# A change to a kernel

A Trainium2 kernel in raw Bass. Each change is traced through the code before it is run; then its result is given, and at the end why.

## The inputs

From the reference program:

~~~python
kernel_name = 'mk_metaformer_d2_conv_nhwc768_r4_8c67d3'
~~~

The reference program's inputs, by name, type and shape:

~~~text
x: float32 [1, 16, 16, 192]
L0_conv_w_qkv: float32 [192, 576]
L0_conv_b_qkv: float32 [576]
L0_conv_w_o: float32 [192, 192]
L0_conv_b_o: float32 [192]
L0_conv_rel_pos_h: float32 [31, 16]
L0_conv_rel_pos_w: float32 [31, 16]
L0_ffn_router_W: float32 [8, 192]
L0_ffn_gate_W_0: float32 [432, 192]
L0_ffn_gate_W_1: float32 [528, 192]
L0_ffn_gate_W_2: float32 [624, 192]
L0_ffn_gate_W_3: float32 [752, 192]
L0_ffn_gate_W_4: float32 [896, 192]
L0_ffn_gate_W_5: float32 [1088, 192]
L0_ffn_gate_W_6: float32 [1312, 192]
L0_ffn_gate_W_7: float32 [1584, 192]
L0_ffn_up_W_0: float32 [432, 192]
L0_ffn_up_W_1: float32 [528, 192]
L0_ffn_up_W_2: float32 [624, 192]
L0_ffn_up_W_3: float32 [752, 192]
L0_ffn_up_W_4: float32 [896, 192]
L0_ffn_up_W_5: float32 [1088, 192]
L0_ffn_up_W_6: float32 [1312, 192]
L0_ffn_up_W_7: float32 [1584, 192]
L0_ffn_down_W_0: float32 [192, 432]
L0_ffn_down_W_1: float32 [192, 528]
L0_ffn_down_W_2: float32 [192, 624]
L0_ffn_down_W_3: float32 [192, 752]
L0_ffn_down_W_4: float32 [192, 896]
L0_ffn_down_W_5: float32 [192, 1088]
L0_ffn_down_W_6: float32 [192, 1312]
L0_ffn_down_W_7: float32 [192, 1584]
L1_conv_qkv_w: float32 [576, 192]
L1_conv_qkv_b: float32 [576]
L1_conv_proj_w: float32 [192, 192]
L1_conv_proj_b: float32 [192]
L1_ffn_gate_w: float32 [8, 192]
L1_ffn_gate_b: float32 [8]
L1_ffn_w1: float32 [8, 768, 192]
L1_ffn_b1: float32 [8, 768]
L1_ffn_w2: float32 [8, 192, 768]
L1_ffn_b2: float32 [8, 192]
~~~

## The kernel

This version passes the check below. Parts that the changes do not touch are left out, as marked.

~~~python
from contextlib import ExitStack
import concourse.bass as bass
import numpy as np
from concourse import mybir
P = 128
F32 = mybir.dt.float32
F32R = mybir.dt.float32r
BF16 = mybir.dt.bfloat16
ALU = mybir.AluOpType
ACT = mybir.ActivationFunctionType
AX_X = mybir.AxisListType.X
TOK = 256
TT = TOK // P
GRID = 16
C = 192
CL = C - P
HEADS = 12
HD = C // HEADS
SLOT = 32
HB = P // SLOT
HG = HEADS // HB
QK = HG * P
# ... lines 23 to 31 left out
REL = 2 * GRID - 1
REL_W = GRID - 1 + P
E = 8
# ... lines 35 to 42 left out
UNIT = 32
# ... lines 44 to 50 left out
HALF = C // 2
W_Q, W_K, W_V = 0, QK, 2 * QK
W_END = 2 * QK + C
L_QK, L_V = 0, QK
L_END = QK + C
M_ROUTER = C
M_END = C + E
B_V, B_O, B_GATE = 0, C, 2 * C
B_END = B_GATE + E
# ... lines 60 to 66 stand in the diff
                      bias1_in, bias1_slots, bias2_in, out):
    with ExitStack() as ctx:
        def sb(name, shape, dtype=F32):
            return ctx.enter_context(nc.sbuf_tensor(name, [P] + shape, dtype))
# ... lines 71 to 73 left out
        att_hi = sb("att_hi", [W_END])
        att_lo = sb("att_lo", [L_END])
        att_mid = sb("att_mid", [2, M_END])
        par = sb("par", [2, B_END])
        rel_t = sb("rel_t", [2, REL_W])
# ... lines 79 to 81 left out
        small = const[:, 3 * P:C_QK]
        bias_qk = const[:, C_QK:CONST_W].rearrange("p (l g) -> p l g", l=2)
        ones = sb("ones", [P])
# ... lines 85 to 94 left out
        xn = sb("xn", [TT, C + CL])
        xnT = sb("xnT", [2, TOK])
        stats = sb("stats", [TT, 6])
        mean_var = sb("mean_var", [TT, 2])
        var_eps = sb("var_eps", [TT])
        rstd = sb("rstd", [TT])
        parts = sb("parts", [6, HG, TOK], F32R)
        q_low, q_parts, k_hi, k_lo, rel_hi, rel_lo = (parts[:, i] for i in range(6))
        rel_t_hi, rel_t_lo = (part.rearrange("p g t -> p (g t)")[:, 0:2 * REL_W].rearrange("p (a c) -> p a c", a=2)
                              for part in (rel_hi, rel_lo))
        scratch = sb("scratch", [SCRATCH])
        used = [0]
        def carve(n):
            used[0] += n
            return scratch[:, used[0] - n:used[0]]
        o_slot, kT, relT = (carve(HG * TOK).rearrange("p (g t) -> p g t", g=HG) for _ in range(3))
        v1 = sb("v1", [TT, HEADS, SLOT])
# ... lines 112 to 120 left out
        chosen = parts[:].rearrange("p a g t -> p (a g t)")[:, 0:TT * E * SLOTS].rearrange("p (t e s) -> p t e s", t=TT, e=E)
        xn_parts = parts[:].rearrange("p a g t -> p (a g t)")[:, TT * E * SLOTS:TT * E * SLOTS + 2 * TT * (C + CL)]
# ... lines 123 to 159 left out
        job_chosen = parts[:].rearrange("p a g t -> p (a g t)")[:, TT * E * SLOTS + 2 * TT * (C + CL):][:, 0:JOBS * TT * SLOTS].rearrange(
# ... lines 161 to 180 left out
        bank = [ctx.enter_context(nc.psum_tensor(f"bank{i}", [P, BANK], F32)) for i in range(8)]
# ... lines 182 to 184 left out
        v_landed, mid_landed = sem("v_landed"), sem("mid_landed")
# ... lines 186 to 191 left out
        xnT_psum, xnT_act, xnT_vec = sem("xnT_psum"), sem("xnT_act"), sem("xnT_vec")
        q_psum, k_psum, v_psum, rel_psum = sem("q_psum"), sem("k_psum"), sem("v_psum"), sem("rel_psum")
        biases_set, table_hi, table_lo = sem("biases_set"), sem("table_hi"), sem("table_lo")
        q_rounded, q_split = sem("q_rounded"), sem("q_split")
        k_ready, k_rounded, k_split, v_ready = sem("k_ready"), sem("k_rounded"), sem("k_split"), sem("v_ready")
        rel_half, rel_ready, rel_rounded, rel_split = sem("rel_half"), sem("rel_ready"), sem("rel_rounded"), sem("rel_split")
# ... lines 198 to 235 left out
        first_step = [[next(n for n, step in enumerate(ss) if step[0] == e) for e in range(ss[-1][0] + 1)] + [len(ss)]
                      for ss in steps_of_layer]
        tiles_of = (TILES0, [TILES1] * E)
        stream_of = [[[(i, b) for i, e in enumerate(part[layer]) for b in range(tiles_of[layer][e])] for part in (WIDE, NARROW)]
# ... lines 240 to 253 left out
        def pieces_of(layer, q, m):
            pieces = []
            for col, (i, b) in enumerate(blocks_of(layer, q, m)):
# ... lines 257 to 261 left out
        def finished_in(layer, part, m):
            return [i for i, b in blocks_of(layer, 0 if part == 0 else UNITS, m)
                    if b + 1 == tiles_of[layer][(WIDE, NARROW)[part][layer][i]]]
        def combined_at(layer, i):
            m = max(m for part in range(2) for m in range(MACROS[layer]) if i in finished_in(layer, part, m))
# ... lines 267 to 271 left out
        def y_bank_of(layer, i):
            return bank[5 + (i % 2 if layer == 0 else 0)]
        WEIGHTED_ORDER = [(0, 0), (1, 0), (0, 1), (0, 2), (1, 3), (0, 3), (0, 4), (0, 5)]
# ... lines 275 to 281 stand in the diff
            act = n // 2 if layer == 1 else 0
            return n - act, act
        def wait_hidden(eng, layer, sems, n):
# ... lines 285 to 340 left out
        def steps_of(layer, e):
            return range(first_step[layer][e], first_step[layer][e + 1])
        def turned_by_act(n):
# ... lines 344 to 349 stand in the diff
        def wait_probsT(eng, n):
            if turned_by_act(n):
                eng.wait_ge(probsT_act, (n + 1) // 3)
# ... lines 353 to 356 left out
        def _(sp):
# ... lines 358 to 362 left out
            sp.dma_start(att_mid[0:HALF], weights_mid[0]).then_inc(mid_landed, 16)
# ... lines 364 to 368 left out
            sp.dma_start(att_hi[:], weights_hi[1]).then_inc(att_landed[1], 16)
            sp.dma_start(att_lo[:], weights_lo[1]).then_inc(att_landed[1], 16)
            sp.dma_start(att_mid[0:HALF], weights_mid[1]).then_inc(mid_landed, 16)
# ... lines 372 to 388 left out
        def _(pool):
            nc.gpsimd.memset(v1[:, :, :, HD:HD + 1], 1.0).then_inc(ones_set, 1)
            nc.gpsimd.memset(v1[:, :, :, HD + 1:SLOT], 0.0).then_inc(ones_set, 1)
            nc.gpsimd.memset(ones[:], 1.0).then_inc(ones_set, 1)
            nc.gpsimd.memset(minus_half[:], -0.5).then_inc(half_set, 1)
            pool.wait_ge(half_set, 1)
            for n in range(4):
                layer = n // 2
# ... lines 397 to 402 stand in the diff
                    nc.gpsimd.tensor_tensor(rel_t_lo[:], rel_t[:], rel_t_hi[:].bitcast(F32), ALU.subtract).then_inc(table_lo, 1)
                    pool.wait_ge(onehot_landed, 16)
                    nc.gpsimd.tensor_copy(onehot_r[:], onehot[:]).then_inc(ones_set, 1)
                    nc.gpsimd.tensor_copy(ones_b[:], ones[:]).then_inc(ones_set, 1)
                    pool.wait_ge(const_landed, 16)
                    nc.gpsimd.tensor_copy(upper_b[:], upper).then_inc(ones_set, 1)
                if n % 2 == 0:
                    for g in range(HG):
                        pool.wait_ge(k_ready, HG * layer + g + 1)
# ... lines 412 to 421 stand in the diff
                        nc.gpsimd.tensor_tensor(xn_lo[:, t], xn[:, t], xn_hi[:, t].bitcast(F32), ALU.subtract).then_inc(xn_split, 1)
                    if layer == 0:
                        pool.wait_ge(xn_split, TT)
                        pool.wait_ge(xnT_psum, 2)
                        nc.gpsimd.tensor_tensor(acc, x[:], acc, ALU.add).then_inc(acc_ready, 1)
# ... lines 427 to 433 left out
                    for part, i in WEIGHTED_ORDER:
                        e = (WIDE, NARROW)[part][layer][i]
                        for t in range(TT):
                            if part == 0:
# ... lines 438 to 440 left out
                            nc.gpsimd.tensor_scalar(to, of, place[:, t, e:e + 1], gate[:, t, e:e + 1],
                                                    ALU.is_equal, ALU.mult).then_inc(weighted_ready, 1)
        @block.scalar
        def _(act):
            def norm_T(n):
                act.wait_ge(xnT_psum, n + 1)
                rows = P if n % 2 == 0 else HALF
                nc.scalar.copy(xnT[0:rows, 0, :], bank[6][0:rows, 0:TOK]).then_inc(xnT_act, 1)
# ... lines 449 to 455 left out
            def load_table(func):
                nc.scalar.activation(table_of[0:1, :], ones[0:1, 0:1], func)
            def copy_o(layer, g):
                act.wait_ge(o_psum, layer * HG + g + 1)
                nc.scalar.copy(o_slot[:, g, :], bank[6 + g % 2][:, 0:TOK]).then_inc(o_copied, 1)
            def copy_turned(layer, m):
                sems = main[layer]
                act.wait_ge(sems["hT_psum"], (layer + 1) * m + 1)
                if layer == 0:
                    n = len(blocks_of(0, 0, m))
                    nc.scalar.copy(hT[:, 0:n].rearrange("p b s -> p (b s)"), bank[7][:, 0:n * P]).then_inc(sems["hT_act"], 1)
# ... lines 467 to 496 left out
            nc.scalar.dma_start(att_hi[:, 0:W_V], weights_hi[0][:, 0:W_V]).then_inc(att_landed[0], 16)
            nc.scalar.dma_start(att_lo[:, 0:L_V], weights_lo[0][:, 0:L_V]).then_inc(att_landed[0], 16)
            nc.scalar.dma_start(att_hi[:, W_V:W_END], weights_hi[0][:, W_V:W_END]).then_inc(v_landed, 16)
            nc.scalar.dma_start(att_lo[:, L_V:L_END], weights_lo[0][:, L_V:L_END]).then_inc(v_landed, 16)
            act.wait_ge(ones_set, 3)
            load_table(ACT.Exp)
            for layer in range(2):
                scale_x(2 * layer)
                norm_T(2 * layer)
                act.wait_ge(const_landed, 16)
# ... lines 507 to 525 stand in the diff
                        act.wait_ge(max_ready, head + 1)
                        if head >= HB:
                            act.wait_ge(probsT_psum, head - HB + 1)
                        if h == 0 and layer == 0:
# ... lines 530 to 535 left out
                    if h >= 2 and turned_by_act(layer * HEADS + h - 2):
# ... lines 537 to 539 left out
                        nc.scalar.copy(probsT[:, head % TRING], bank[4 + head % 2][:]).then_inc(probsT_act, 1)
# ... lines 541 to 544 left out
                nc.scalar.copy(oT[0:HALF, 0, :], bank[7][0:HALF, 0:TOK]).then_inc(oT_ready, 1)
                act.wait_ge(oT_psum, 2 * layer + 2)
                nc.scalar.copy(oT[0:HALF, 1, :], bank[2][0:HALF, 0:TOK]).then_inc(oT_ready, 1)
# ... lines 548 to 556 left out
                for batch in range(2):
                    act.wait_ge(xe_psum, 4 * layer + 2 * batch + 1)
                    nc.scalar.copy(xe_hi[:, 4 * batch:4 * batch + 4], bank[2 * batch][:, 0:4 * SLOTS].rearrange("p (e s) -> p e s", e=4)).then_inc(xe_act, 1)
# ... lines 560 to 573 left out
        def _(dve):
# ... lines 575 to 583 left out
            def norm(n):
# ... lines 585 to 595 left out
                nc.vector.tensor_scalar(var_eps[:], mean_var[:, :, 1], LN_EPS[n], None, ALU.add).then_inc(stats_ready, 1)
                if n % 2 == 1:
                    dve.wait_ge(xnT_psum, n + 1)
                    nc.vector.tensor_copy(xnT[0:HALF, 1, :], bank[7][0:HALF, 0:TOK]).then_inc(xnT_vec, 1)
                    dve.wait_ge(rstd_ready, n + 1)
                    nc.vector.scalar_tensor_tensor(shift[:], mean_var[:, :, 0], -1.0, rstd[:], ALU.mult, ALU.mult).then_inc(shift_ready, 1)
                else:
                    dve.wait_ge(rstd_ready, n + 1)
                    nc.vector.scalar_tensor_tensor(shift[:, 1:2], mean_var[:, 1, 0:1], -1.0, rstd[:, 1:2], ALU.mult, ALU.mult).then_inc(shift_ready, 1)
                    nc.vector.tensor_scalar(xn[:, 0, 0:P], x[:, 0, 0:P], mean_var[:, 0, 0:1], rstd[:, 0:1],
                                            ALU.subtract, ALU.mult)
                    nc.vector.tensor_scalar(xn[:, 0, P:2 * P].rearrange("p (a c) -> p a c", a=2),
                                            x[:, 0, P:C].unsqueeze(1).to_broadcast([P, 2, CL]), mean_var[:, 0, 0:1], rstd[:, 0:1],
                                            ALU.subtract, ALU.mult).then_inc(xn_turned, 1)
                    dve.wait_ge(xnT_psum, n + 1)
                    nc.vector.tensor_copy(xnT[:, 1, :], bank[7][:, 0:TOK]).then_inc(xnT_vec, 1)
# ... lines 612 to 624 stand in the diff
                    nc.vector.tensor_tensor(v1[:, t, :, 0:HD], bank[6 + t][:, 0:C].rearrange("p (h d) -> p h d", d=HD),
                                            par[:, layer, B_V:B_V + C].rearrange("p (h d) -> p h d", d=HD), ALU.add).then_inc(v_ready, 1)
                step(nc.vector.tensor_scalar(router_mean[:], bank[7][:, TOK:TOK + E], -1.0 / C, None, ALU.mult))
# ... lines 628 to 642 stand in the diff
                        nc.vector.tensor_reduce(neg_max[:, h, :], bank[h % HB][:].rearrange("p (t k) -> p t k", t=TT),
                                                AX_X, ALU.max, negate=True).then_inc(max_ready, 1)
                    if h >= 2 and not turned_by_act(layer * HEADS + h - 2):
# ... lines 646 to 649 left out
                def normalise(part, heads):
                    dve.wait_ge(o_turned, 2 * layer + part + 1)
                    n = heads.stop - heads.start
                    for t in range(TT):
                        o = bank[t][:, 0:QK].rearrange("p (h d) -> p h d", d=SLOT)[:, heads]
                        step(nc.vector.reciprocal(o_sum[:, t, heads], o[:, :, HD]))
                        nc.vector.tensor_tensor(o_tok[:, t, HD * heads.start:HD * heads.stop].rearrange("p (h d) -> p h d", d=HD), o[:, :, 0:HD],
                                                o_sum[:, t, heads].unsqueeze(2).to_broadcast([P, n, HD]), ALU.mult).then_inc(o_ready, 1)
                normalise(0, slice(0, 2 * HB))
                for t in range(TT):
                    step(nc.vector.tensor_tensor(x[:, t, :], x[:, t, :], par[:, layer, B_O:B_O + C], ALU.add))
                normalise(1, slice(2 * HB, HEADS))
                dve.wait_ge(proj_psum, layer + 1)
                for t in range(TT):
                    nc.vector.tensor_tensor(x[:, t, :], x[:, t, :], bank[4][:, t * C:(t + 1) * C], ALU.add).then_inc(x_added, 1)
# ... lines 665 to 668 left out
            def route(layer):
# ... lines 670 to 675 left out
                both(lambda t: nc.vector.scalar_tensor_tensor(logit[:, t], bank[5][:, t * E:(t + 1) * E], rstd[:, t:t + 1],
                                                              par[:, layer, B_GATE:B_GATE + E], ALU.mult, ALU.add))
# ... lines 678 to 680 left out
                numbers = small[:, 4:4 + E].unsqueeze(1).to_broadcast([P, TT, E])
# ... lines 682 to 684 left out
                nc.vector.tensor_scalar(neg_top, largest[:, :, 0], -1.0, None, ALU.mult).then_inc(logit_ready, 1)
                dve.wait_ge(vec_step, last)
                nc.vector.tensor_tensor(mask[:], picks[:], second[:], ALU.add).then_inc(picked, 1)
                round_xn(layer)
                dve.wait_ge(place_psum, layer + 1)
                nc.vector.scalar_tensor_tensor(place[:], bank[4][:, 0:TT * E].rearrange("p (t e) -> p t e", e=E), 1.0, mask[:],
                                               ALU.add, ALU.mult).then_inc(place_ready, 1)
                dve.wait_ge(place_ready, layer + 1)
            def gates(layer):
                dve.wait_ge(exp_ready, TT * (layer + 1))
                if layer == 0:
                    step(nc.vector.reciprocal(total, total))
                    step(nc.vector.tensor_tensor(gate[:], ex[:], mask[:], ALU.mult))
                else:
                    step(nc.vector.tensor_tensor(gate[:], ex[:], mask[:], ALU.mult))
                    step(nc.vector.tensor_reduce(red[:, 4], gate[:], AX_X, ALU.add))
                    step(nc.vector.reciprocal(total, red[:, 4]))
                nc.vector.tensor_tensor(gate[:], gate[:], total.unsqueeze(2).to_broadcast([P, TT, E]), ALU.mult).then_inc(gate_ready, 1)
# ... lines 703 to 710 left out
            def copy_sums(layer, m):
                sems = main[layer]
                for part, ready, rows in ((0, "wide_ready", slice(0, SLOTS)), (1, "narrow_ready", slice(SLOTS, P))):
                    for i in finished_in(layer, part, m):
# ... lines 715 to 718 left out
            def main_macros(layer, ms):
                sems = main[layer]
                for m in ms:
# ... lines 722 to 725 left out
                    if layer == 0:
                        n = columns_of(0, m)
                        dve.wait_ge(sems["silu_ready"], m + 1)
                        nc.vector.tensor_tensor(gated[:, 0:n], gated[:, 0:n], first_bank(m, 1)[:, 0:n], ALU.mult).then_inc(sems["h_ready"], 1)
                    else:
                        dve.wait_ge(sems["first_psum"], m + 1)
                        for half in range(2):
                            cols = slice(half * HALF1, (half + 1) * HALF1)
                            nc.vector.tensor_tensor(gated[:, cols], first_bank(m, half)[:, 0:HALF1], bias1_of[:, m, cols], ALU.add).then_inc(sems["h_ready"], 1)
# ... lines 735 to 755 left out
            def stream(layer, sems, ns):
                for n in ns:
# ... lines 758 to 762 left out
                    if layer == 0:
                        nc.vector.tensor_tensor(hidden[0:m, n % RING, 0], silu_g[0:m, n % 2, :], up_bank(n)[0:m, 1], ALU.mult).then_inc(sems["hidden_vec"], 1)
                    elif not hidden_by_act(layer, n):
                        for u in range(2):
                            ins = nc.vector.tensor_scalar(hidden[:, n % RING, u], up_bank(n)[:, u], job_bias_of(e, u, t), 0.0, ALU.add, ALU.max)
# ... lines 768 to 789 left out
            def place_jobs():
# ... lines 791 to 799 left out
                step(nc.vector.tensor_reduce(job_bias, product, AX_X, ALU.add))
            def pick_job(k):
                for t in range(TT):
                    nc.vector.tensor_scalar(job_chosen[:, k, t], places, job_place[:, t, k:k + 1], None, ALU.is_equal).then_inc(job_picked, 1)
                    nc.vector.tensor_scalar(job_weighted[:, k, t], places, job_place[:, t, k:k + 1], job_gate[:, t, k:k + 1],
                                            ALU.is_equal, ALU.mult).then_inc(job_picked, 1)
            def copy_tokens(done, tokens, new_hi, new_lo):
                hi, lo = tokens
                nc.vector.tensor_copy(hi, new_hi).then_inc(done, 1)
                for half in range(2):
                    rows = slice(CL * half, CL * (half + 1))
                    nc.vector.tensor_copy(lo[rows, half], new_lo[rows]).then_inc(done, 1)
# ... lines 812 to 817 left out
            def extra(i, e):
                done = over_chosen[i]
                nc.vector.tensor_scalar(over_place[:], place[:, :, e], -float(i * SLOTS), None, ALU.add).then_inc(done, 1)
                dve.wait_ge(done, OVER_CHOSEN * e + 1)
                for t in range(TT):
                    nc.vector.tensor_scalar(chosen[:, t, 0, :], places, over_place[:, t:t + 1], None, ALU.is_equal).then_inc(done, 1)
                    nc.vector.tensor_scalar(over_weighted[:, t, 0, :], places, over_place[:, t:t + 1], gate[:, t, e:e + 1],
                                            ALU.is_equal, ALU.mult).then_inc(done, 1)
                dve.wait_ge(over_gathered[i], e + 1)
                for half in range(2):
                    rows = slice(CL * half, CL * (half + 1))
                    nc.vector.tensor_scalar(over_xe_lo[rows, 1 - half], places[rows], 0.0, None, ALU.mult).then_inc(over_x[i], 1)
# ... lines 830 to 884 left out
            nc.vector.tensor_scalar(bias_ks[:], bias_qk[:, :, HG:2 * HG], SCALE, None, ALU.mult).then_inc(biases_set, 1)
            nc.vector.tensor_scalar(bias_qm[:], bias_qk[:, :, 0:HG], small[:, 2:3], None, ALU.mult).then_inc(biases_set, 1)
# ... lines 887 to 891 left out
            for t in range(TT):
                nc.vector.tensor_tensor(x[:, t, :], acc[:, t], bank[4][:, t * C:(t + 1) * C], ALU.add).then_inc(moe_done, 1)
# ... lines 894 to 898 left out
            for t in range(TT):
                nc.vector.tensor_tensor(x[:, t, :], x[:, t, :], bank[4][:, t * C:(t + 1) * C], ALU.add).then_inc(x_ready, 2)
        @block.tensor
        def _(pe):
            def keep_clock(n, b=3):
                pe.wait_ge(ones_set, 3)
                for _ in range(n):
                    nc.tensor.matmul(bank[b][:, 0:P], ones[:], ones[:], start=True, stop=True)
            def norm_T(n):
                if n == 2:
                    pe.wait_ge(moe_done, TT)
                for t in range(TT):
                    cols = slice(t * P, (t + 1) * P)
                    if n % 2 == 0:
# ... lines 913 to 916 left out
                        nc.tensor.transpose(bank[6][:, cols], xn[:, t, 0:P], ident)
                        last = nc.tensor.transpose(bank[7][:, cols], xn[:, t, P:2 * P], ident)
                    else:
                        pe.wait_ge(x_added, TT * (n // 2) + t + 1)
                        nc.tensor.transpose(bank[6][0:HALF, cols], x[:, t, 0:HALF], ident)
                        last = nc.tensor.transpose(bank[7][0:HALF, cols], x[:, t, HALF:C], ident)
                last.then_inc(xnT_psum, 1)
                if n % 2 == 1:
                    keep_clock(KEEP_TAIL)
                pe.wait_ge(xnT_act, n + 1)
                pe.wait_ge(xnT_vec, n + 1)
            def project(layer):
                lower = (slice(0, CL), slice(CL, P))
                for which in range(2):
                    for g in range(HG):
# ... lines 932 to 952 stand in the diff
                                            start=False, stop=True, tile_position=(rows.start, 0), skip_group_check=True)
                last.then_inc(v_psum, 1)
            def relative():
# ... lines 956 to 965 stand in the diff
                        line = lines[:, i].unsqueeze(1).to_broadcast([P, LINES, HG, GRID])
# ... lines 967 to 995 stand in the diff
                head = layer * HEADS + h
                pe.wait_ge(probs_ready, TT * (head + 1))
                if head >= 2:
# ... lines 999 to 1004 left out
            def weigh(layer, g):
# ... lines 1006 to 1009 left out
                for k in range(TT):
                    for b in range(HB):
                        h = HB * g + b
                        last = nc.tensor.matmul(bank[6 + g % 2][SLOT * b:SLOT * (b + 1), 0:TOK], v1[:, k, h, :],
                                                probsT[:, (layer * HEADS + h) % TRING, k, :], start=k == 0, stop=k == TT - 1,
                                                tile_position=(0, SLOT * b))
                last.then_inc(o_psum, 1)
            def attend(layer):
                pe.wait_ge(att_landed[layer], 32)
# ... lines 1019 to 1042 stand in the diff
                pe.wait_ge(v_ready, TT * (layer + 1))
                for h in range(HEADS):
                    if h % 2 == 0 and 0 < h and h + 2 < HEADS:
                        scores(layer, h // 2 + 1)
# ... lines 1047 to 1056 left out
                for t in range(TT):
                    last = nc.tensor.transpose(bank[7][0:HALF, t * P:(t + 1) * P], o_tok[:, t, 0:HALF], ident)
# ... lines 1059 to 1064 left out
                for t in range(TT):
                    nc.tensor.matmul(bank[4][:, t * C:(t + 1) * C], oT[0:HALF, 0, t * P:(t + 1) * P], att_mid[0:HALF, 0, 0:C],
                                     start=t == 0, stop=False, skip_group_check=True)
                pe.wait_ge(o_ready, TT * (2 * layer + 2))
                for t in range(TT):
                    last = nc.tensor.transpose(bank[2][0:HALF, t * P:(t + 1) * P], o_tok[:, t, HALF:C], ident)
                last.then_inc(oT_psum, 1)
                keep_clock(KEEP_TAIL)
                pe.wait_ge(oT_ready, 2 * layer + 2)
                for t in range(TT):
                    last = nc.tensor.matmul(bank[4][:, t * C:(t + 1) * C], oT[0:HALF, 1, t * P:(t + 1) * P], att_mid[0:HALF, 1, 0:C],
                                            start=False, stop=True, skip_group_check=True)
                last.then_inc(proj_psum, 1)
                keep_clock(KEEP_TAIL)
            def router(layer):
                pe.wait_ge(router_centred, layer + 1)
                for t in range(TT):
                    for c in range(2):
                        last = nc.tensor.matmul(bank[5][:, t * E:(t + 1) * E], xnT[0:HALF, c, t * P:(t + 1) * P],
                                                att_mid[0:HALF, c, M_ROUTER:M_END], start=c == 0, stop=c == 1)
                last.then_inc(logit_psum, 1)
                keep_clock(KEEP_ROUTE)
            def places_of(layer):
# ... lines 1088 to 1090 left out
                nc.tensor.matmul(bank[4][:, 0:TT * E], upper_b[:], both, start=True, stop=False, skip_group_check=True)
                nc.tensor.matmul(bank[4][:, E:2 * E], ones_b[:], mask[:, 0], start=False, stop=True, skip_group_check=True)
                for t in range(TT):
                    last = nc.tensor.matmul(bank[4][:, 2 * E:3 * E], ones_b[:], mask[:, t], start=False, stop=t == TT - 1,
                                            skip_group_check=True)
                last.then_inc(place_psum, 1)
                keep_clock(KEEP_PLACE)
            def gather(out_ap, c, tokens, ready=None):
                for i, part in enumerate((xn_hi, xn_lo)):
                    for t in range(TT):
                        if ready is not None and i == 0:
                            pe.wait_ge(chosen_ready, ready + t + 1)
                        last = nc.tensor.matmul(out_ap, part[:, t, c * P:(c + 1) * P], tokens(t),
                                                start=i == 0 and t == 0, stop=i == 1 and t == TT - 1)
                return last
            def first_products(layer, n, tokens, begin):
# ... lines 1107 to 1113 left out
                nc.tensor.matmul(tile[:, 0], w0[:, begin + long[0]:begin + long[0] + m], hi, start=True, stop=False,
                                 skip_group_check=True)
                nc.tensor.matmul(tile.rearrange("p u s -> p (u s)"), w0[:, begin + short:begin + short + m],
                                 lo.rearrange("p u s -> p (u s)"), start=False, stop=False, skip_group_check=True)
                return nc.tensor.matmul(tile[:, 1], w0[:, begin + long[1]:begin + long[1] + m], hi, start=False, stop=True,
                                        skip_group_check=True)
# ... lines 1120 to 1129 left out
            def combine(layer, sems, e, turned, first, last):
                pe.wait_ge(sems["y_ready"], e + 1)
                for t in range(TT):
                    ins = nc.tensor.matmul(bank[4][:, t * C:(t + 1) * C], turned[0:SLOTS, t * P:(t + 1) * P], y_out[0:SLOTS, e % 2, :],
                                           start=first and t == 0, stop=last, skip_group_check=True)
# ... lines 1135 to 1144 left out
            def combine_main(layer, i):
# ... lines 1146 to 1148 left out
                for t in range(TT):
                    ins = nc.tensor.matmul(bank[4][:, t * C:(t + 1) * C], weightedT[:, i, t * P:(t + 1) * P], y_out[:, i % 3, :],
                                           start=layer == 0 and i == 0 and t == 0, stop=i == GROUPS - 1, skip_group_check=True)
                ins.then_inc(sems["combined"], 1)
            def first_upper(layer, m):
# ... lines 1154 to 1163 left out
                for which in range(2):
                    for q in range(QUADS):
                        rows = slice(UNIT * q, UNIT * (q + 1))
                        for i, b, n, col in pieces_of(layer, q, m):
# ... lines 1168 to 1172 left out
                            nc.tensor.matmul(first_bank(m, which)[rows, to:to + wide], xe_hi[:, e, tokens_at(q, i)], w0[:, at:at + wide],
                                             start=col == 0, stop=False, tile_position=(0, UNIT * q), skip_group_check=True)
            def first_lower(layer, m):
                for q in range(QUADS):
                    rows = slice(UNIT * q, UNIT * (q + 1))
                    for i, b, n, col in pieces_of(layer, q, m):
# ... lines 1179 to 1183 left out
                        for which in range(2):
                            part = slice(CL * which, CL * (which + 1))
                            last = nc.tensor.matmul(first_bank(m, which)[rows, to:to + wide], xe_lo[part, e, tokens_at(q, i)],
                                                    w0[part, at:at + wide], start=False, stop=True, tile_position=(CL * which, UNIT * q),
                                                    skip_group_check=True)
                last.then_inc(main[layer]["first_psum"], 1)
            def turn_hidden(layer, m):
# ... lines 1191 to 1198 left out
                else:
                    for half in range(2):
                        pe.wait_ge(sems["h_ready"], 2 * m + half + 1)
                        if m > 0:
                            pe.wait_ge(sems["hT_vec" if half else "hT_act"], m)
# ... lines 1204 to 1207 left out
            def down_main(layer, m):
# ... lines 1209 to 1211 left out
                for col in range(count):
                    if layer == 1 and col == STEPS1:
                        pe.wait_ge(sems["hT_vec"], m + 1)
                    for q in range(QUADS):
# ... lines 1216 to 1222 left out
                        last = nc.tensor.matmul(y_bank_of(layer, i)[UNIT * q:UNIT * (q + 1), 0:C], hT[0:k, col, UNIT * q:UNIT * (q + 1)],
                                                w0[0:k, at:at + C], start=b == 0, stop=b + 1 == tiles_of[layer][e],
                                                tile_position=(0, UNIT * q), skip_group_check=True)
# ... lines 1226 to 1367 left out
    for axis, name in enumerate(("L0_conv_rel_pos_h", "L0_conv_rel_pos_w")):
# ... lines 1369 to 1410 left out
~~~

## The check

Each version is built for the chip and then run in the instruction-level simulator with its race detector on. The run must end, and the outputs must be finite and agree with the reference within bounds. A version can fail by a data race, a semaphore race, a deadlock, NaN or inf, wrong values, a read of memory that it has not written, or a refusal by the build. The simulator fills memory that was never written with NaN and refuses most reads of bytes that still belong to an earlier tile.

## Change 1, to the kernel above

~~~diff
--- before.py
+++ after.py
@@ -60,7 +60,7 @@
 C_QK = 3 * P + 4 + E
 CONST_W = C_QK + 2 * 2 * HG
 SCRATCH = HG * TOK * 3 + (HB + TRING) * TT * TOK
-KEEP_START, KEEP_TURN, KEEP_SCORES, KEEP_FIRST, KEEP_ROUTE, KEEP_PLACE, KEEP_NORM = 18, 7, (8, 6), (4, 6), 7, 4, 15
+KEEP_START, KEEP_SCORES, KEEP_FIRST, KEEP_ROUTE, KEEP_PLACE, KEEP_NORM = 16, 6, (4, 6), 7, 4, 15
 KEEP_TAIL = 2
 LN_EPS = [1e-6, 1e-5, 1e-6, 1e-5]
 def metaformer_kernel(nc, x_in, weights_hi, weights_lo, weights_mid, params, rel_in, const_in, experts0, experts1,
@@ -275,7 +275,7 @@
         def weighted_count(round_):
             need = {(0, 2 * round_), (0, 2 * round_ + 1), (1, UNITS * (2 * round_ // UNITS)), (1, UNITS * ((2 * round_ + 1) // UNITS))}
             return TT * (1 + max(WEIGHTED_ORDER.index(n) for n in need))
-        REL_BANKS = ((4, 0), (2, 3))
+        REL_BANKS = ((2, 3), (4, 5))
         def hidden_by_act(layer, n):
             return layer == 1 and n % 2 == 1
         def hidden_counts(layer, n):
@@ -344,6 +344,8 @@
             return n % 3 == 2
         def k_bank(g):
             return bank[(0, 1, 5)[g]][:, 0:TOK]
+        def half_of(lines, g, half):
+            return lines[:, g, :].rearrange("p (r c) -> p c r", c=GRID)[:, 8 * half:8 * half + 8]
         def wait_ring(eng, head):
             if head >= TRING:
                 eng.wait_ge(o_psum, (head - TRING) // HB + 1)
@@ -397,6 +399,7 @@
                 pool.wait_ge(stats_ready, n + 1)
                 nc.gpsimd.tensor_tensor(rstd[:], var_eps[:], minus_half[:].to_broadcast([P, TT]), ALU.pow).then_inc(rstd_ready, 1)
                 if n == 0:
+                    pool.wait_ge(xnT_vec, 1)
                     pool.wait_ge(rel_landed, 16)
                     nc.gpsimd.tensor_copy(rel_t_hi[:], rel_t[:]).then_inc(table_hi, 1)
                     pool.wait_ge(table_hi, 1)
@@ -412,10 +415,12 @@
                         pool.wait_ge(k_rounded, HG * layer + g + 1)
                         nc.gpsimd.tensor_tensor(k_lo[:, g], kT[:, g], k_hi[:, g].bitcast(F32), ALU.subtract).then_inc(k_split, 1)
                     if layer == 0:
-                        for g in range(HG):
-                            pool.wait_ge(rel_ready, 2 * (g + 1))
-                            pool.wait_ge(rel_rounded, g + 1)
-                            nc.gpsimd.tensor_tensor(rel_lo[:, g], relT[:, g], rel_hi[:, g].bitcast(F32), ALU.subtract).then_inc(rel_split, 1)
+                        for half in range(2):
+                            for g in range(HG):
+                                pool.wait_ge(rel_ready, HG * half + g + 1)
+                                pool.wait_ge(rel_rounded, HG * half + g + 1)
+                                nc.gpsimd.tensor_tensor(half_of(rel_lo, g, half), half_of(relT, g, half),
+                                                        half_of(rel_hi, g, half).bitcast(F32), ALU.subtract).then_inc(rel_split, 1)
                 else:
                     pool.wait_ge(xn_rounded, layer + 1)
                     for t in range(TT):
@@ -507,19 +512,33 @@
                 act.wait_ge(biases_set, 2)
                 if layer == 1:
                     act.wait_ge(scores_psum, HEADS)
-                for g in range(HG):
+                def keep_q_low(g):
                     act.wait_ge(q_psum, HG * layer + g + 1)
                     nc.scalar.activation(q_low[:, g, :], bank[2 + g][:, 0:TOK], ACT.Identity, bias=bias_qm[:, layer, g:g + 1],
                                          scale=small[:, 2:3]).then_inc(q_rounded, 1)
+                def keep_k(g):
                     act.wait_ge(k_rounded, HG * layer + g + 1)
                     nc.scalar.activation(kT[:, g, :], k_bank(g), ACT.Identity, bias=bias_ks[:, layer, g:g + 1],
                                          scale=SCALE).then_inc(k_ready, 1)
                 if layer == 0:
-                    act.wait_ge(rel_psum, 1)
+                    for g in range(HG):
+                        keep_q_low(g)
+                    for g in range(HG):
+                        keep_k(g)
+                else:
+                    for g in range(HG):
+                        keep_q_low(g)
+                        keep_k(g)
+                if layer == 0:
                     for half in range(2):
+                        act.wait_ge(rel_psum, half + 1)
                         rows = relT[:].rearrange("p g (r c) -> p r g c", c=GRID)[:, 8 * half:8 * half + 8]
                         nc.scalar.activation(rows, bank[REL_BANKS[0][half]][:, 0:HG * P].rearrange("p (r g c) -> p r g c", r=8, g=HG),
                                              ACT.Copy, scale=small[:, 1:2]).then_inc(rel_half, 1)
+                    for half in range(2):
+                        for g in range(HG):
+                            act.wait_ge(rel_ready, HG * half + g + 1)
+                            nc.scalar.copy(half_of(rel_hi, g, half), half_of(relT, g, half)).then_inc(rel_rounded, 1)
                 for h in range(HEADS + 2):
                     if h < HEADS:
                         head = layer * HEADS + h
@@ -612,13 +631,23 @@
             def attend(layer):
                 if layer == 1:
                     dve.wait_ge(scores_psum, HEADS)
-                for g in range(HG):
+                def round_k(g):
                     dve.wait_ge(k_psum, HG * layer + g + 1)
                     nc.vector.tensor_scalar(k_hi[:, g, :], k_bank(g), bias_qk[:, layer, HG + g:HG + g + 1], SCALE,
                                             ALU.add, ALU.mult).then_inc(k_rounded, 1)
+                def split_q(g):
                     dve.wait_ge(q_rounded, HG * layer + g + 1)
                     nc.vector.scalar_tensor_tensor(q_parts[:, g], bank[2 + g][:, 0:TOK], bias_qk[:, layer, g:g + 1],
                                                    q_low[:, g].bitcast(F32), ALU.add, ALU.subtract).then_inc(q_split, 1)
+                if layer == 0:
+                    for g in range(HG):
+                        split_q(g)
+                    for g in range(HG):
+                        round_k(g)
+                else:
+                    for g in range(HG):
+                        round_k(g)
+                        split_q(g)
                 dve.wait_ge(v_psum, layer + 1)
                 dve.wait_ge(par_landed, 16)
                 for t in range(TT):
@@ -628,15 +657,13 @@
                 nc.vector.tensor_tensor(att_mid[0:HALF, :, M_ROUTER:M_END], att_mid[0:HALF, :, M_ROUTER:M_END],
                                         router_mean[0:HALF].unsqueeze(1).to_broadcast([HALF, 2, E]), ALU.add).then_inc(router_centred, 1)
                 if layer == 0:
-                    dve.wait_ge(rel_psum, 2)
                     dve.wait_ge(rel_half, 2)
-                    for g in range(HG):
-                        for half, b in enumerate(REL_BANKS[1]):
-                            cols = relT[:, g, :].rearrange("p (r c) -> p c r", c=GRID)[:, 8 * half:8 * half + 8]
+                    for half, b in enumerate(REL_BANKS[1]):
+                        dve.wait_ge(rel_psum, 3 + half)
+                        for g in range(HG):
                             new = bank[b][:, 0:HG * P].rearrange("p (c g r) -> p c g r", c=8, g=HG)[:, :, g]
-                            nc.vector.scalar_tensor_tensor(cols, new, small[:, 2:3], cols, ALU.mult, ALU.add).then_inc(rel_ready, 1)
-                        dve.wait_ge(rel_ready, 2 * (g + 1))
-                        nc.vector.tensor_copy(rel_hi[:, g], relT[:, g]).then_inc(rel_rounded, 1)
+                            nc.vector.scalar_tensor_tensor(half_of(relT, g, half), new, small[:, 2:3], half_of(relT, g, half),
+                                                           ALU.mult, ALU.add).then_inc(rel_ready, 1)
                 for h in range(HEADS + 2):
                     if h < HEADS:
                         dve.wait_ge(scores_psum, layer * HEADS + h + 1)
@@ -932,21 +959,25 @@
                         out_ap = k_bank(g) if which == 0 else bank[2 + g][:, 0:TOK]
                         at = (W_K, W_Q)[which] + g * P
                         nc.tensor.matmul(out_ap, att_hi[:, at:at + P], xnT[:, 0, :], start=True, stop=False)
-                if layer == 0:
-                    pe.wait_ge(v_landed, 32)
-                    pe.wait_ge(mid_landed, 16)
-                for c in range(2):
-                    nc.tensor.matmul(bank[7][:, TOK:TOK + E], ones[0:HALF, :], att_mid[0:HALF, c, M_ROUTER:M_END],
-                                     start=c == 0, stop=c == 1, skip_group_check=True)
-                for t in range(TT):
-                    nc.tensor.matmul(bank[6 + t][:, 0:C], xnT[:, 0, t * P:(t + 1) * P], att_hi[:, W_V:W_V + C],
-                                     start=True, stop=False, skip_group_check=True)
+                def upper_v():
+                    for c in range(2):
+                        nc.tensor.matmul(bank[7][:, TOK:TOK + E], ones[0:HALF, :], att_mid[0:HALF, c, M_ROUTER:M_END],
+                                         start=c == 0, stop=c == 1, skip_group_check=True)
+                    for t in range(TT):
+                        nc.tensor.matmul(bank[6 + t][:, 0:C], xnT[:, 0, t * P:(t + 1) * P], att_hi[:, W_V:W_V + C],
+                                         start=True, stop=False, skip_group_check=True)
+                if layer == 1:
+                    upper_v()
                 for g in range(HG):
                     for which, done in ((0, k_psum), (1, q_psum)):
                         out_ap = k_bank(g) if which == 0 else bank[2 + g][:, 0:TOK]
                         rows = lower[which]
                         nc.tensor.matmul(out_ap, att_lo[rows, L_QK + g * P:L_QK + (g + 1) * P], xnT[rows, 1, :],
                                          start=False, stop=True, tile_position=(rows.start, 0)).then_inc(done, 1)
+                if layer == 0:
+                    pe.wait_ge(v_landed, 32)
+                    pe.wait_ge(mid_landed, 16)
+                    upper_v()
                 for t in range(TT):
                     rows = lower[t]
                     last = nc.tensor.matmul(bank[6 + t][:, 0:C], xnT[rows, 1, t * P:(t + 1) * P], att_lo[rows, L_V:L_V + C],
@@ -956,10 +987,10 @@
                 pe.wait_ge(table_lo, 1)
                 pe.wait_ge(q_split, HG)
                 for axis, banks in enumerate(REL_BANKS):
+                    if axis == 1:
+                        pe.wait_ge(k_ready, HG)
                     order = "p g (r c) -> p r g c" if axis == 0 else "p g (r c) -> p c g r"
                     lines = q_parts.rearrange(order, c=GRID)
-                    if axis == 0:
-                        pe.wait_ge(k_ready, 1)
                     for i in range(GRID):
                         at = (i % 8) * HG * GRID
                         out_ap = bank[banks[i // 8]][:, at:at + LINES * HG * GRID].rearrange("p (a g c) -> p a g c", a=LINES, g=HG)
@@ -967,29 +998,34 @@
                         for table in (rel_t_hi, rel_t_lo):
                             last = nc.tensor.matmul(out_ap, table[:, axis, GRID - 1 - i:GRID - 1 - i + P], line,
                                                     start=table is rel_t_hi, stop=table is rel_t_lo, skip_group_check=True)
-                    last.then_inc(rel_psum, 1)
-            def scores(layer, pair):
+                        if i % 8 == 7:
+                            last.then_inc(rel_psum, 1)
+            def scores(layer, pair, parts_of=(0, 1)):
                 heads = (2 * pair, 2 * pair + 1)
                 g = heads[0] // HB
-                pe.wait_ge(q_split, HG * layer + g + 1)
-                pe.wait_ge(k_rounded, HG * layer + g + 1)
-                pe.wait_ge(k_split, HG * layer + g + 1)
-                if layer == 0:
-                    pe.wait_ge(rel_split, g + 1)
+                if 0 in parts_of:
+                    pe.wait_ge(q_split, HG * layer + g + 1)
+                    pe.wait_ge(k_rounded, HG * layer + g + 1)
+                    pe.wait_ge(k_split, HG * layer + g + 1)
+                if layer == 0 and 1 in parts_of:
+                    pe.wait_ge(rel_split, HG + g + 1)
                 for h in heads:
                     if layer * HEADS + h >= HB:
                         pe.wait_ge(probs_ready, TT * (layer * HEADS + h - HB + 1))
-                terms = [(q_parts, k_hi), (q_parts, k_lo)]
+                terms = [(0, q_parts, k_hi), (0, q_parts, k_lo)]
                 if layer == 0:
-                    terms += [(rel_hi, None), (rel_lo, None)]
-                for t in range(TT):
-                    for i, (left, right) in enumerate(terms):
+                    terms += [(1, rel_hi, None), (1, rel_lo, None)]
+                for t in range(TT):
+                    for i, (part, left, right) in enumerate(terms):
+                        if part not in parts_of:
+                            continue
                         for h in heads:
                             b = h % HB
                             rows = slice(SLOT * b, SLOT * (b + 1))
                             last = nc.tensor.matmul(bank[b][:, t * TOK:(t + 1) * TOK], left[rows, g, t * P:(t + 1) * P],
                                                     right[rows, g, :] if right is not None else onehot_r[rows, :],
-                                                    start=i == 0, stop=i == len(terms) - 1, tile_position=(SLOT * b, 0))
+                                                    start=i == 0, stop=i == len(terms) - 1, tile_position=(SLOT * b, 0),
+                                                    skip_group_check=True)
                             if t == TT - 1 and i == len(terms) - 1:
                                 last.then_inc(scores_psum, 1)
             def turn(layer, h):
@@ -1019,24 +1055,22 @@
                 if layer == 1:
                     pe.wait_ge(mid_landed, 32)
                 project(layer)
-                if layer == 0:
-                    pe.wait_ge(q_split, 1)
-                    keep_clock(KEEP_TURN, 2)
-                    relative()
                 pe.wait_ge(ones_set, 4)
                 if layer == 0:
-                    pe.wait_ge(k_ready, HG)
-                    keep_clock(KEEP_SCORES[0], 5)
+                    relative()
+                    pe.wait_ge(rel_half, 2)
+                    for pair in range(2):
+                        scores(0, pair, (0,))
+                    scores(0, 0, (1,))
+                    pe.wait_ge(rel_ready, 2 * HG)
+                    scores(0, 1, (1,))
                 else:
                     pe.wait_ge(q_split, HG + 1)
-                    keep_clock(KEEP_SCORES[1], 2)
+                    keep_clock(KEEP_SCORES, 2)
                     pe.wait_ge(k_ready, HG + 2)
-                scores(layer, 0)
-                if layer == 0:
-                    pe.wait_ge(rel_ready, 2 * HG)
-                else:
+                    scores(1, 0)
                     pe.wait_ge(q_split, HG + 2)
-                scores(layer, 1)
+                    scores(1, 1)
                 pe.wait_ge(k_ready, HG * (layer + 1))
                 pe.wait_ge(q_split, HG * (layer + 1))
                 keep_clock(KEEP_FIRST[layer], 5)
~~~

### Trace

**Step 1. The hunks in order.**
- Constants: KEEP_TURN goes, KEEP_START becomes 16, KEEP_SCORES becomes a scalar.
- REL_BANKS becomes ((2,3),(4,5)).
- `half_of(lines, g, half)` is a new view: columns r*16+c, c in 8*half..8*half+7.
- Pool: an added `xnT_vec` wait at n == 0; `rel_lo` is made by half, then g, on `rel_ready`, `rel_rounded`, `rel_split`.
- ScalarE: q_low and kT are reordered for layer 0; `rel_psum` is waited per half; ScalarE now writes `rel_hi`.
- VectorE: `split_q` runs before `round_k` in layer 0; the relT sums run by half and wait for `rel_psum` 3 + half.
- PE `project`: for layer 0 the upper V products move after the K and Q lower products.
- PE `relative`: `rel_psum` is raised four times, and axis 1 waits for `k_ready` HG.
- PE `scores`: `parts_of` splits the q·k terms from the relative terms.
- PE `attend`: a new order for pairs 0 and 1 of layer 0.

**Step 2. Pool's `xnT_vec` wait: can it block?** VectorE's norm(0) raises `xnT_vec` after `rstd_ready` 1. Pool raises `rstd_ready` just above the new wait. PE's transposes use x or xn, and none of the printed lines needs `table_hi` before norm ends. There is no cycle.

**Step 3. The layer 0 projection.** PE raises k_psum and q_psum for g = 0..2 before waiting for V's weights. ScalarE runs `keep_q_low(0..2)` on q_psum 1..3, then `keep_k` on k_rounded 1..3. VectorE runs `split_q(0..2)` on q_rounded 1..3, then `round_k(0..2)` on k_psum. Each split needs only an earlier ScalarE step, and each keep_k needs only a VectorE step that follows all splits. The chain ends. K's banks 0, 1, 5 are read by VectorE and then by ScalarE, ordered by k_rounded. V's banks 6 and 7 were released by xnT_act and xnT_vec, as before.

**Step 4. Are the PSUM banks free when `relative()` writes them?** Axis 0 goes to banks 2 and 3, which held q for g = 0 and 1. `pe.wait_ge(q_split, HG)` covers VectorE's reads, and each of those waited for q_rounded, so ScalarE's reads are covered too. Axis 1 goes to banks 4 and 5. Bank 4 held q for g = 2, and bank 5 held k for g = 2; `pe.wait_ge(k_ready, HG)` closes bank 5.

For the scores, pair 0 uses banks 0 and 1 (covered by k_ready 3), and pair 1 uses banks 2 and 3, read by ScalarE's relT copies: `pe.wait_ge(rel_half, 2)` closes those. The later clock matmuls in bank 5 follow `pe.wait_ge(rel_ready, 2 * HG)`, after VectorE's last read there. The banks are ordered.

**Step 5. The semaphore counts of the relative terms.** rel_psum reaches 1 and 2 after axis 0's halves, 3 and 4 after axis 1's. ScalarE waits for 1 and 2; VectorE waits for rel_half 2, then 3 and 4. rel_ready counts 1..3 for half 0 and 4..6 for half 1. rel_rounded and rel_split count the same way. `scores` for g = 0 waits for rel_split 4, which is half 1 of g = 0; g = 2 waits for 6. The counts fit, and PE needs none of them before it raises rel_psum 4, so there is no deadlock.

**Step 6. Which bytes does ScalarE's `rel_hi` write touch, and who still reads them?** The question arises because `rel_t_hi, rel_t_lo` are views of the first 2*REL_W columns of `rel_hi` and `rel_lo`. REL_W = 15 + 128 = 143, so the tables fill flat columns 0..285, and axis 1 starts at 143.

PE's axis 1 second half, i = 8..15, reads `table[:, axis, GRID - 1 - i:GRID - 1 - i + P]`. At i = 8 that is 143 + 7 .. 143 + 134, columns 150..277. At i = 15 it is columns 143..270.

ScalarE's first write is `nc.scalar.copy(half_of(rel_hi, g, half), ...)` with half = 0, g = 0. It covers columns r*16 + 0..7 for r = 0..15, for instance 160..167 and 240..247. These lie inside the table columns that i = 8..15 reads.

**Step 7. Does anything order that write after those reads?** ScalarE waits for `rel_ready` HG*0 + 0 + 1 = 1. VectorE raised that after `dve.wait_ge(rel_psum, 3 + half)` with half = 0, so after rel_psum 3. PE raises 3 on the last matmul of i = 7. The matmuls of i = 8..15 come after it and end at rel_psum 4.

ScalarE's other waits are rel_psum 1 and 2 and its own chain; none implies 4. VectorE waits for 4 only before half 1, after raising rel_ready 1..3. So the copy for half 0, g = 0 is unordered with 16 PE matmuls (the i = 8..15 hi and lo products, eight of which read `rel_t_hi`). The g = 1 write, columns 256..511, meets columns 256..277 as well.

Pool repeats the pattern. Its half 0 write to `rel_lo` waits for rel_ready 1 and rel_rounded 1, while PE may still read `rel_t_lo`. The removed code waited for `rel_psum` 2, which then meant both axes done, before any rel_hi write. The Trainium skill's overview page says the engines run in parallel and synchronise only through semaphores, so this is a write-after-read race.

**Step 8. Do the split score groups keep their sums?** Call `scores(0, 0, (0,))`, head 0, bank 0. At t = 0, i = 0 starts on columns 0..255, and i = 1 adds k_lo. At t = 1, i = 0 starts again on columns 256..511 of the same bank: 512 fp32 make 2 KiB.

The Trainium skill's PSUM page states that a starting matmul clears the written bits over the whole 2 KiB bank in the quadrants it writes. So t = 0's bits are clear while its q·k sum stands.

Then `scores(0, 0, (1,))` at t = 0 issues rel_hi with start = False: the bits are clear, so it overwrites the q·k sum, and rel_lo adds to that. At t = 1 the bits are set and the terms add correctly. Heads 0..3 of layer 0 lose q·k for tokens 0..127. Previously all four terms of t = 0 were issued before t = 1 started, so nothing was lost. This gives finite but wrong scores, with certainty.

**Step 9. The remaining places.** Later pairs use both parts in one call and keep the old order. Layer 1 keeps its old order in all four blocks. The split copies on ScalarE and Pool use SBUF operands only, which those engines may access. The removed clock matmuls carried no needed wait, because `relative` waits for q_split 3 and k_ready 3 itself.

**Step 10. Weighing.** Two faults stand. The missing order between PE's second half of axis 1 and the first writes into `rel_hi` and `rel_lo` is met while the relative tables are still in use, before any relative score term exists. The overwritten q·k sums would show only when the outputs are compared. A detector that judges by semaphore order should report the race on every schedule; if it looked only at actual overlap in time, the wrong values would remain. The forecast is a data race on the columns that the table shares with `rel_hi`, with wrong values as the second possibility.

Verdict before the run: it fails with a data race (chance of passing: 3 in 100).

### Result

The version failed with a data race.

~~~text
RaceCondition: Single-core race (core 0)
WRITE(parts) without proper synchronization with prior op READ(parts) which is PE instruction #87, but this WRITE is only synchronized with PE instructions through #86.
Prior Instruction I-2964 :  PE Matmult out=[dt.float32@bank5_set:[[512, 128], [1, 144]]] in=[dt.float32r@parts_set+776:[[4608, 128], [0, 3], [16, 48]], dt.float32r@parts_set+3222:[[4608, 128], [1, 128]]] start_tensor_calc=True stop_tensor_calc=False tile_size=(128, 128) tile_position=(0, 0) 
Current Instruction I-331 : ACT TensorCopy wait:S[rel_ready]>=1 out=[dt.float32r@parts_set+3072:[[4608, 128], [1, 8], [16, 16]]] in=[dt.float32@scratch_set+1536:[[7424, 128], [1, 8], [16, 16]]]  update:S[rel_rounded]++1
~~~

## Trying a fix

Steps 6 and 7 found it: PE #87 is the i = 8 matmul into bank5, reading table column 150 (3222 - 3072); I-331 is ScalarE's first `rel_hi` copy, covered only through #86. ScalarE must await `rel_psum` 4, which also covers Pool. Step 8's bank-clearing `start` needs mending too.

~~~diff
--- before.py
+++ after.py
@@ -536,4 +536,5 @@
                         nc.scalar.activation(rows, bank[REL_BANKS[0][half]][:, 0:HG * P].rearrange("p (r g c) -> p r g c", r=8, g=HG),
                                              ACT.Copy, scale=small[:, 1:2]).then_inc(rel_half, 1)
+                    act.wait_ge(rel_psum, 4)
                     for half in range(2):
                         for g in range(HG):
@@ -1025,5 +1026,5 @@
                             last = nc.tensor.matmul(bank[b][:, t * TOK:(t + 1) * TOK], left[rows, g, t * P:(t + 1) * P],
                                                     right[rows, g, :] if right is not None else onehot_r[rows, :],
-                                                    start=i == 0, stop=i == len(terms) - 1, tile_position=(SLOT * b, 0),
+                                                    start=t == 0 and i == 0, stop=i == len(terms) - 1, tile_position=(SLOT * b, 0),
                                                     skip_group_check=True)
                             if t == TT - 1 and i == len(terms) - 1:
~~~

PE raises `rel_psum` 4 after its last table read, needing only earlier ScalarE steps, so no cycle forms; Pool inherits the order through `rel_rounded`. With one `start` per bank, t = 1's first product finds clear bits and overwrites, and the relative terms add to both halves. The remaining risk is the interleaved half views of `relT` and `rel_hi`, shared by concurrent engines, if the detector judges their spans rather than their bytes. Chance of passing: 85 in 100.

The patched version passed the check.

The run confirms that both hunks together pass; neither was tested alone, and the patched version was not run on a chip. The patch cures the overlap but gives up rounding half 0 during the remaining axis 1 matmuls, even for g = 2, which shares no table columns. "must await" is too strong: VectorE could wait instead. "needing only earlier ScalarE steps" omits Pool's `table_lo` and VectorE's `q_split`, which also come earlier.

## Why change 1 failed

The deciding rule, from the overview page, is that engines are ordered only by semaphores. Before the change, VectorE's wait for both axes stood before every rounding copy into `rel_hi`, and Pool's subtractions into `rel_lo` inherited that order through `rel_rounded`. On a chip the table could be overwritten while matmuls still read it, so harm is possible (not run).

The trace in hindsight. Steps 6 and 7 decided it.

Step 7 is false in one detail: "The g = 1 write, columns 256..511" should read eight columns in every sixteen from 256 to 503; it still meets the columns that i = 8 reads, at 256..263 and 272..277.

The second fault, step 8, agrees with the PSUM page's 2 KiB zero region, but the failing run stopped earlier, so its wrong values were not seen. The patched version lacks it, since each bank is cleared once per head. Pool's matching write to `rel_lo` in step 7 is, by its printed waits, unordered with the reads of `rel_t_lo` in the same way, though the message does not report it; in the patched version `rel_rounded` carries ScalarE's new wait to it.

To carry over. When a wait is split into halves so that consumers start sooner, check every buffer written after the earlier wait for bytes, aliased views included, that the producer's remaining instructions still read or write. When matmul groups sharing a PSUM bank are split, check which start clears the other's written bits.
